# A change to a kernel

A Trainium2 kernel in raw Bass. Each change is traced through the code before it is run; then its result is given, and at the end why.

## The inputs

The reference program's inputs, by name, type and shape:

~~~text
x: float32 [1, 512, 512]
ctx_1024: float32 [1, 8192, 512]
L0_xattn_Wq: float32 [512, 512]
L0_xattn_bq: float32 [512]
L0_xattn_Wk: float32 [512, 512]
L0_xattn_bk: float32 [512]
L0_xattn_Wv: float32 [512, 512]
L0_xattn_bv: float32 [512]
L0_xattn_Wo: float32 [512, 512]
L0_xattn_bo: float32 [512]
L0_attn_W_qkv: float32 [512, 1536]
L0_attn_qn_w: float32 [512]
L0_attn_kn_w: float32 [512]
L0_attn_W_out: float32 [512, 512]
L0_attn_b_out: float32 [512]
L0_ffn_Wr: float32 [512, 8]
L0_ffn_router_bias: float32 [8]
L0_ffn_Wg: float32 [4, 512, 256]
L0_ffn_Wu: float32 [4, 512, 256]
L0_ffn_Wd: float32 [4, 256, 512]
L0_ffn_conv_w: float32 [4, 1, 512]
L0_ffn_conv_b: float32 [512]
~~~

## The kernel

This version passes the check below. Parts that the changes do not touch are left out, as marked.

~~~python
from contextlib import ExitStack
import concourse.bass as bass
from concourse import mybir
ALU = mybir.AluOpType
ACT = mybir.ActivationFunctionType
AX = mybir.AxisListType
F32 = mybir.dt.float32
F32R = mybir.dt.float32r
P = 128
D = 512
C = D // P
T = 512
TT = T // P
# ... lines 14 to 16 left out
TILES = KEYS // P
SB = 16
NSB = TILES // SB
AHEAD = SB + 6
RING = 22
PB = 4
CNB = 3
HALF = T // 2
# ... lines 25 to 35 left out
LEAD = 3
SUB_LEAD = 8
PAIRED = ((NSB - 1) * SB - 2, NSB * SB - 2)
E = 8
EM = 4
HID = 256
IC = HID // P
# ... lines 43 to 49 stand in the diff
PIECE = C * HID
PIECES = [("g", 0), ("u", 0), ("g", 1), ("u", 1), ("d", 0), ("g", 2), ("u", 2), ("d", 1), ("g", 3), ("u", 3),
          ("d", 2), ("d", 3)]
COLS = {}
NCOLS = 0
for _name, _n in (("bq", C), ("bk", C), ("bv", C), ("qn", C), ("conv_b", C), ("conv_w", C * TAPS), ("wr", C * E)):
    COLS[_name] = NCOLS
# ... lines 57 to 63 stand in the diff
        def sem(name):
            return stack.enter_context(nc.semaphore(name))
        bank = stack.enter_context(nc.psum_tensor("bank", [P, 8, 512], F32))
        ident = sb("ident", [P, P])
        cols = sb("cols", [P, NCOLS])
        rows = sb("rows", [P, NROWS])
        xs = sb("xs", [P, TT, D])
# ... lines 71 to 76 left out
        ones = sb("ones", [P, 1])
# ... lines 78 to 80 left out
        def col(name, i):
            a = COLS[name] + i
            return cols[:, a:a + 1]
        def row(name):
            a, b = ROWS[name]
            return rows[:, a:b]
        def at(kib, name, shape, dt=F32):
            size = 4
            for n in shape[1:]:
                size *= n
            assert kib * 1024 + size <= ARENA * 1024
            return nc.alloc_sbuf_tensor_at(name, shape, dt, offset=base + int(kib * 1024))
        def parts(kib, name, shape):
            size = 4
            for n in shape[1:]:
# ... lines 96 to 110 stand in the diff
        ct = [parts(128 + 8 * b, f"ct{b}", [P, C, PK]) for b in range(2)]
        cn = [parts((112, 120, 160)[b], f"cn{b}", [P, 2, D]) for b in range(CNB)]
        ring = at(64, "ring", [P, RING, T])
        ph = [at((0, 2, 4, 176)[b], f"ph{b}", [P, T], F32R) for b in range(PB)]
        pl = [at((6, 8, 10, 178)[b], f"pl{b}", [P, T], F32R) for b in range(PB)]
        top = [at(12 + 2 * b, f"top{b}", [P, T]) for b in range(2)]
        shift_b = [at(108 + 2 * b, f"shift_b{b}", [P, T]) for b in range(2)]
        psum_keys = at(168, "psum_keys", [P, T])
        alpha_b = at(170, "alpha_b", [P, T])
        acc = xn
        small = at(175.5, "small", [P, 11 * TT])
        def stat(n, width=1):
            return small[:, n * TT:(n + width) * TT]
        block_max, run_max, shift_q, key_bias, biased_max, inv_den = (stat(n) for n in range(6))
        kvmask = at(172.5, "kvmask", [P, VW])
# ... lines 126 to 132 stand in the diff
                  "q": at(104, "w2_q_raw", [P, C, D]), "v": at(56, "w2_v_raw", [P, C, D])}
        wout = w2["out"]
        square = at(48, "square", [P, D])
        qs = at(64, "qs", [P, TT, D])
        ks = at(72, "ks", [P, TT, D])
        vs = at(80, "vs", [P, TT, C, VW])
# ... lines 139 to 171 left out
        relu_x = at(56, "relu_x", [P, 2, D])
        hid = [parts(64 + 4 * b, f"hid{b}", [P, T]) for b in range(3)]
        hid_full = [at(76 + 2 * b, f"hid_full{b}", [P, T]) for b in range(2)]
        act_g = [at(80 + 2 * b, f"act_g{b}", [P, T]) for b in range(2)]
        x_loaded = [sem(f"x_loaded{t}") for t in range(TT)]
        cols_loaded = sem("cols_loaded")
# ... lines 178 to 185 stand in the diff
        wq_high = sem("wq_high")
# ... lines 187 to 194 stand in the diff
        w2_high = sem("w2_high")
        w2_ready = sem("w2_ready")
        out_stored = sem("out_stored")
        ident_ready = sem("ident_ready")
        ones_ready = sem("ones_ready")
        pads_ready = sem("pads_ready")
        masks_ready = sem("masks_ready")
        bo_added = sem("bo_added")
# ... lines 203 to 206 left out
        xn_ready = sem("xn_ready")
        xnT_psum = sem("xnT_psum")
        xh_ready = sem("xh_ready")
        xl_ready = sem("xl_ready")
        xf_ready = sem("xf_ready")
        q_psum = sem("q_psum")
        qTh_ready = sem("qTh_ready")
        qTl_ready = sem("qTl_ready")
        qb_step = sem("qb_step")
        wr_high = sem("wr_high")
        wr_ready = sem("wr_ready")
        qk_psum = sem("qk_psum")
        qkh_ready = sem("qkh_ready")
        qkl_ready = sem("qkl_ready")
# ... lines 221 to 241 left out
        pv_done = sem("pv_done")
        acc_added = sem("acc_added")
# ... lines 244 to 254 stand in the diff
        q2_psum = sem("q2_psum")
        k2_psum = sem("k2_psum")
# ... lines 257 to 297 left out
        def products_of(q):
            return (q + 1 + (q in PAIRED)) * C
# ... lines 300 to 325 stand in the diff
                if p == NP + 5:
                    sp.wait_ge(s_done, TILES)
                    sp.dma_start(w2_raw["out"][:], wout_in).then_inc(w2_loaded["out"], 16)
                n = p - AHEAD // 2 + 2
                if 2 <= n < NP:
                    sp.wait_ge(cnl_ready, n - 1)
                    sp.dma_start(raw_n[n % 2][:], ctx_n[n]).then_inc(rawn_loaded[n % 2], 16)
            sp.wait_ge(cnl_ready, NP)
            sp.dma_start(w2_raw["v"][:], wqkv_in[2]).then_inc(w2_loaded["v"], 16)
            sp.wait_ge(exp_done, TILES)
            sp.dma_start(w2_raw["q"][:], wqkv_in[0]).then_inc(w2_loaded["q"], 16)
            sp.wait_ge(pv_done, TILES * C)
            for n in range(2):
                sp.dma_start(piece_raw[n][:], pieces[n]).then_inc(piece_loaded[n], 16)
            for n in range(2, len(PIECES)):
                sp.wait_ge(piece_ready, n - 1)
                sp.dma_start(piece_raw[n % 2][:], pieces[n]).then_inc(piece_loaded[n % 2], 16)
            for t in range(TT):
                sp.wait_ge(out_ready, t + 1)
                sp.dma_start(out[t], xs[:, t, :]).then_inc(out_stored, 16)
            sp.wait_ge(out_stored, 16 * TT)
        @block.gpsimd
        def _(pool):
            pool.memset(ident[:], 0.0).then_inc(ident_ready, 1)
# ... lines 350 to 380 stand in the diff
            made = 2
            for h in range(HG):
# ... lines 383 to 392 left out
            def low_w2(name, h):
                part = slice(2 * h, 2 * h + 2)
                pool.wait_ge(w2_high, 2 * W2_ORDER.index(name) + h + 1)
                pool.tensor_tensor(w2[name][1][:, part, :], w2_raw[name][:, part, :], w2[name][0][:, part, :].bitcast(F32),
                                   ALU.subtract).then_inc(w2_ready, 1)
            for p in range(NP):
                pool.wait_ge(cnh_ready, p + 1)
                pool.tensor_tensor(cn[p % CNB][1][:], raw_n[p % 2][:], cn[p % CNB][0][:].bitcast(F32),
                                   ALU.subtract).then_inc(cnl_ready, 1)
                if 3 <= p % (SB // 2) < 3 + C and p > SB // 2:
                    n, c = p // (SB // 2), p % (SB // 2) - 3
                    pool.wait_ge(alpha_ready, n)
                    pool.wait_ge(acc_added, (n - 1) * C + c + 1)
                    pool.tensor_tensor(acc[:, c, :], acc[:, c, :], alpha_b[:], ALU.mult).then_inc(acc_scaled, 1)
            pool.wait_ge(xl_ready, 2 * TT)
# ... lines 408 to 412 left out
            def split_piece(n):
# ... lines 414 to 416 left out
                pool.tensor_tensor(piece[n][1][:], piece_raw[n % 2][:], piece[n][0][:].bitcast(F32),
                                   ALU.subtract).then_inc(piece_ready, 1)
# ... lines 419 to 425 stand in the diff
            for n in range(4, 8):
                split_piece(n)
# ... lines 428 to 432 left out
            for n in range(10, 12):
                split_piece(n)
# ... lines 435 to 447 stand in the diff
        HEAD_BANKS = (6, 7, 0, 1)
        X2_BANKS = (4, 5, 6, 7)
# ... lines 450 to 453 left out
        def _(act):
            def std_of(n):
                t = n % TT
                act.wait_ge(var_ready, n + 1)
                act.activation(std[:, t:t + 1], var[:, t:t + 1], ACT.Sqrt).then_inc(std_ready, 1)
            def high_xT(n, banks):
                t = n % TT
                act.wait_ge(xnT_psum, n + 1 if n < TT else n + 1 - TT)
                act.copy(xT[0][:, :, t * P:(t + 1) * P],
                         bank[:, banks[t], :].rearrange("p (c t) -> p c t", c=C)).then_inc(xh_ready, 1)
            def apply_of(n):
                t = n % TT
                act.wait_ge(shift_ready, n + 1)
                act.activation(xn[:, t, :], xs[:, t, :], ACT.Identity, bias=shift[:, t:t + 1],
                               scale=rstd[:, t:t + 1]).then_inc(xn_ready, 1)
# ... lines 469 to 490 stand in the diff
                act.wait_ge(rawt_loaded[p % 2], 16 * (p // 2 + 1))
                wait(act, s_done, 2 * p - 2)
                act.copy(ct[p % 2][0][:], raw_t[p % 2][:]).then_inc(cth_ready, 1)
            def high_cn(p):
                act.wait_ge(rawn_loaded[p % 2], 16 * (p // 2 + 1))
                if p >= CNB:
                    act.wait_ge(pv_done, products_of(2 * (p - CNB) + 1))
# ... lines 498 to 519 stand in the diff
            def exponents(q):
# ... lines 521 to 528 stand in the diff
                    act.wait_ge(max_done, TILES)
                act.activation(bank[:, p_bank(q), :], ring[:, q % RING, :], ACT.Exp, scale=SCALE).then_inc(exp_done, 1)
            def spread_shift(n):
                act.wait_ge(shift_psum, n + 1)
                wait(act, sub_done, (n - 1) * SB)
                act.copy(shift_b[n % 2][:], bank[:, MISC, :]).then_inc(shiftb_ready, 1)
            def rescale(n):
                act.wait_ge(alpha_diff, n)
                act.activation(alpha_b[:], alpha_b[:], ACT.Exp, scale=SCALE).then_inc(alpha_ready, 1)
            def high_w2(name, h):
                part = slice(2 * h, 2 * h + 2)
# ... lines 540 to 542 left out
                act.copy(w2[name][0][:, part, :], w2_raw[name][:, part, :]).then_inc(w2_high, 1)
            for s in range(TILES + AHEAD):
# ... lines 545 to 549 left out
                if 0 <= k + LEAD < TILES:
                    exponents(k + LEAD)
# ... lines 552 to 555 left out
                if s % SB == 2 and s > SB and s // SB <= NSB:
# ... lines 557 to 574 stand in the diff
                if t >= 2:
                    high_xT(2 * TT + t - 2, X1_BANKS)
                std_of(TT + t)
                apply_of(TT + t)
# ... lines 579 to 594 left out
            for t in range(TT):
# ... lines 596 to 601 left out
                act.copy(vs[:, t, :, 0:P],
                         bank[:, KQV_BANKS[(3 * t + 2) % 6], :].rearrange("p (c k) -> p c k", c=C)).then_inc(v_ready, 1)
# ... lines 604 to 649 left out
        def _(dve):
# ... lines 651 to 655 left out
            def ln_stats(n):
# ... lines 657 to 659 left out
                dve.tensor_scalar(var[:, t:t + 1], mv[:, t, 1:2], LN_EPS, None, ALU.add).then_inc(var_ready, 1)
            def ln_scale(n):
                t = n % TT
                dve.wait_ge(std_ready, n + 1)
                ln_chain(dve.reciprocal(rstd[:, t:t + 1], std[:, t:t + 1]))
                dve.tensor_scalar(shift[:, t:t + 1], mv[:, t, 0:1], rstd[:, t:t + 1], -1.0, ALU.mult,
                                  ALU.mult).then_inc(shift_ready, 1)
            def low_xT(n, banks):
                t = n % TT
                dve.wait_ge(xh_ready, n + 1)
                dve.tensor_tensor(xT[1][:, :, t * P:(t + 1) * P],
                                  bank[:, banks[t], :].rearrange("p (c t) -> p c t", c=C),
                                  xT[0][:, :, t * P:(t + 1) * P].bitcast(F32), ALU.subtract).then_inc(xl_ready, 1)
# ... lines 673 to 688 stand in the diff
                dve.wait_ge(cth_ready, p + 1)
# ... lines 690 to 722 stand in the diff
            dve.wait_ge(init_done, 2)
            def low_on(c):
                dve.wait_ge(xh_ready, TT + c + 1)
                dve.tensor_tensor(onT[1][:, c, :], acc[:, c, :], onT[0][:, c, :].bitcast(F32),
                                  ALU.subtract).then_inc(xl_ready, 1)
# ... lines 728 to 736 left out
            def new_shift(n):
# ... lines 738 to 741 left out
                dve.tensor_tensor(biased_max[:], block_max[:], key_bias[:], ALU.add).then_inc(top_step, 1)
# ... lines 743 to 746 left out
                dve.tensor_tensor(shift_q[:], run_max[:], key_bias[:], ALU.subtract).then_inc(top_step, 1)
            def shrink(n):
                dve.wait_ge(shiftb_ready, n + 1)
                wait(dve, acc_scaled, (n - 1) * C)
                dve.tensor_tensor(alpha_b[:], shift_b[(n - 1) % 2][:], shift_b[n % 2][:],
                                  ALU.subtract).then_inc(alpha_diff, 1)
            def lower_by_shift(q):
                dve.wait_ge(shiftb_ready, q // SB + 1)
                dve.wait_ge(kept, q + 1)
                dve.tensor_tensor(ring[:, q % RING, :], ring[:, q % RING, :], shift_b[q // SB % 2][:],
                                  ALU.subtract).then_inc(sub_done, 1)
            def low_p(q):
                dve.wait_ge(exp_done, q + 1)
                dve.wait_ge(ph_ready, q + 1)
                if q >= PB:
                    dve.wait_ge(pv_done, products_of(q - PB))
                dve.tensor_tensor(pl[q % PB][:], bank[:, p_bank(q), :], ph[q % PB][:].bitcast(F32),
                                  ALU.subtract).then_inc(pl_ready, 1)
            def add_den(q):
# ... lines 766 to 770 left out
                if q % SB == 0:
                    dve.wait_ge(alpha_ready, n)
                    dve.tensor_tensor(psum_keys[:], psum_keys[:], alpha_b[:], ALU.mult).then_inc(den_step, 1)
                    dve.wait_ge(den_step, n)
                dve.tensor_tensor(psum_keys[:], psum_keys[:], bank[:, p_bank(q), :], ALU.add).then_inc(den_done, 1)
            def add_acc(n, c):
# ... lines 777 to 781 left out
                if n == 0:
                    dve.tensor_copy(acc[:, c, :], bank[:, c, :]).then_inc(acc_added, 1)
                else:
                    dve.wait_ge(acc_scaled, (n - 1) * C + c + 1)
# ... lines 786 to 792 stand in the diff
            lowered = 0
            for s in range(TILES + AHEAD - LEAD + 1):
# ... lines 795 to 808 left out
                if s % SB == 3 and s > 2 * SB and s // SB <= NSB:
# ... lines 810 to 812 left out
            dve.wait_ge(den_psum, 1)
# ... lines 814 to 835 stand in the diff
                ln_stats(TT + t)
                ln_scale(TT + t)
            low_xT(2 * TT + 1, X1_BANKS)
            def over_rms(t, s):
                n = 2 * t + s
                dve.wait_ge(q_ssq, n + 1)
                dve.tensor_scalar(rms[:, t, s:s + 1], ssq[:, t, s:s + 1], 1.0 / D, RMS_EPS, ALU.mult,
                                  ALU.add).then_inc(ms_ready, 1)
                dve.wait_ge(rms_ready, n + 1)
                dve.reciprocal(rrms[:, t, s:s + 1], rms[:, t, s:s + 1]).then_inc(rrms_ready, 1)
            for t in range(TT):
                over_rms(t, 0)
                dve.wait_ge(rrms_ready, 2 * t + 1)
                dve.scalar_tensor_tensor(out=ks[:, t, :], in0=bank[:, KQV_BANKS[3 * t % 6], :], scalar=rrms[:, t, 0:1],
                                         in1=row("kn"), op0=ALU.mult, op1=ALU.mult).then_inc(kw_ready, 1)
# ... lines 851 to 856 left out
            for c in range(C):
                dve.wait_ge(kv_psum, c + 1)
                dve.tensor_tensor(kv[:, c, :], bank[:, KV_BANKS[c], 0:VW], kvmask[:], ALU.mult).then_inc(kv_ready, 1)
# ... lines 860 to 977 left out
            for t in range(TT):
                dve.wait_ge(down_psum, (M - 1) * TT + t + 1)
                wait(dve, xs_added, last_term[t])
                dve.scalar_tensor_tensor(out=xs[:, t, :], in0=bank[:, 4 + t, :], scalar=cw[:, t, EM - 1:EM],
                                         in1=xs[:, t, :], op0=ALU.mult, op1=ALU.add).then_inc(out_ready, 1)
        @block.tensor
        def _(pe):
# ... lines 985 to 988 left out
            def project(dst, lhs, rhs, starts=True, stops=True, cols=slice(0, 512), rows=slice(0, P)):
                n = len(lhs)
                for c in range(n):
                    (a_h, a_l), (b_h, b_l) = lhs[c], rhs[c]
                    for k, (a, b) in enumerate(((a_h, b_h), (a_h, b_l), (a_l, b_h))):
                        ins = pe.matmul(bank[rows, dst, cols], a, b, start=(starts and c == 0 and k == 0),
                                        stop=(stops and c == n - 1 and k == 2))
                return ins
            def cut(w, c, a, b):
                return w[0][:, c, a:b], w[1][:, c, a:b]
            pe.wait_ge(ident_ready, 2)
            def warm(products):
                for n in range(products):
                    pe.matmul(bank[:, 7, 0:P], ident[:], ident[:], start=True, stop=True)
            warm(WARM)
# ... lines 1004 to 1044 stand in the diff
                    ins = pe.matmul(bank[:, dst, :], ct[i // 2 % 2][1][:, c, keys], qk[0][:, c, :], start=False,
                                    stop=(c == C - 1))
# ... lines 1047 to 1054 left out
            def values(q):
                pe.wait_ge(cnl_ready, q // 2 + 1)
                pe.wait_ge(pl_ready, q + 1)
                for c in range(C):
                    if q % SB == 0 and q > 0:
                        pe.wait_ge(acc_added, (q // SB - 1) * C + c + 1)
                    ins = weighted(q, c)
                    ins.then_inc(pv_done, 1)
            def transpose_top(n):
# ... lines 1064 to 1068 left out
                transpose_tile(top[n % 2][:].unsqueeze(1), 0, MISC).then_inc(top_psum, 1)
# ... lines 1070 to 1077 left out
            for s in range(TILES + AHEAD - 2):
                k = s - AHEAD
# ... lines 1080 to 1090 stand in the diff
                    transpose_shift(s // SB - 1)
                if k in PAIRED:
# ... lines 1093 to 1097 left out
                    values(k)
            pe.wait_ge(cnl_ready, NP)
# ... lines 1100 to 1110 stand in the diff
                    pe.wait_ge(shiftb_ready, NSB)
# ... lines 1112 to 1146 stand in the diff
                wait(pe, qrT_ready, t - 1)
                for c in range(C):
                    ins = pe.transpose(bank[:, QT_BANKS[t % 2], c * P:(c + 1) * P], qs[:, t, c * P:(c + 1) * P], ident[:])
                ins.then_inc(qsT_psum, 1)
            pe.wait_ge(w2_ready, 2 * 3)
            for t in range(TT):
                pe.wait_ge(xl_ready, 2 * TT + t + 1)
                for s, (w, done) in enumerate(((w2["k"], k2_psum), (w2["q"], q2_psum), (w2["v"], v2_psum))):
                    n = 3 * t + s
                    if n < 4:
                        pe.wait_ge(x1_ready, n + 1)
                    elif n < 6:
                        pe.wait_ge(xl_ready, 2 * TT + n - 3)
                    if n >= 6:
                        pe.wait_ge((kw_ready, qs_ready, v_ready)[s], t - 1)
                    project(KQV_BANKS[n % 6], [cut(xT, c, t * P, (t + 1) * P) for c in range(C)],
                            [cut(w, c, 0, D) for c in range(C)]).then_inc(done, 1)
                if t < 2:
                    transpose_x1(t + 2)
                if t >= 1:
                    if t == 1:
                        pe.wait_ge(xl_ready, 3 * TT - 1)
                    if t == 2:
                        pe.wait_ge(xl_ready, 3 * TT)
# ... lines 1171 to 1190 left out
                linear(t)
            def transpose_heads(t):
# ... lines 1193 to 1199 stand in the diff
            transpose_heads(1)
            pe.wait_ge(w2_ready, 2 * len(W2_ORDER))
            for t in range(TT):
                pe.wait_ge(xl_ready, 3 * TT + t + 1)
# ... lines 1204 to 1206 left out
                project(HEAD_BANKS[t], [cut(xT, c, t * P, (t + 1) * P) for c in range(C)],
                        [cut(wout, c, 0, D) for c in range(C)]).then_inc(z_psum, 1)
                if t < 2:
                    transpose_heads(t + 2)
            def route():
                pe.wait_ge(xf_ready, 1)
                pe.wait_ge(xl_ready, 5 * TT)
                pe.wait_ge(wr_ready, 1)
                project(4, [cut(wr, c, 0, E) for c in range(C)], [cut(xT, c, 0, T) for c in range(C)],
                        rows=slice(0, E)).then_inc(route_psum, 1)
            def expert(kind, e, chunks):
                return [w[:].rearrange("p (c n) -> p c n", c=chunks) for w in piece[order[kind, e]]]
            def gates(m, part=slice(0, T)):
                e, i = m // IC, m % IC
                pe.wait_ge(xl_ready, 4 * TT + part.stop // P)
# ... lines 1222 to 1279 left out
def kernel(x, ctx_1024, L0_xattn_Wq, L0_xattn_bq, L0_xattn_Wk, L0_xattn_bk, L0_xattn_Wv, L0_xattn_bv, L0_xattn_Wo,
# ... lines 1281 to 1285 left out
    def on_partitions(w):
        w = np.asarray(w)
        return np.ascontiguousarray(w.reshape(-1, P, w.shape[-1]).transpose(1, 0, 2))
# ... lines 1289 to 1291 left out
    wqkv = np.asarray(L0_attn_W_qkv)
    matrices = {"g": L0_ffn_Wg, "u": L0_ffn_Wu, "d": L0_ffn_Wd}
    arrays = {
        "x": np.ascontiguousarray(np.asarray(x)[0].reshape(TT, P, D)),
        "ctx_t": np.ascontiguousarray(ctx.transpose(0, 4, 3, 1, 2).reshape(NP, P, C, PK)),
# ... lines 1297 to 1304 stand in the diff
        "cols_in": np.ascontiguousarray(np.concatenate(
            [column(L0_xattn_bq), column(L0_xattn_bk), column(L0_xattn_bv), column(L0_attn_qn_w),
             column(L0_ffn_conv_b),
             np.asarray(L0_ffn_conv_w).reshape(TAPS, C, P).transpose(2, 1, 0).reshape(P, C * TAPS),
             on_partitions(L0_ffn_Wr).reshape(P, C * E)], axis=1)),
# ... lines 1310 to 1319 left out
~~~

## The check

Each version is built for the chip and then run in the instruction-level simulator with its race detector on. The run must end, and the outputs must be finite and agree with the reference within bounds. A version can fail by a data race, a semaphore race, a deadlock, NaN or inf, wrong values, a read of memory that it has not written, or a refusal by the build. The simulator fills memory that was never written with NaN and refuses most reads of bytes that still belong to an earlier tile. The race detector takes semaphore waits and drains, with what follows from them, as order. Queue order serves between TensorE's matmuls and transposes, except in the row-tile case below; on another engine it does not order a compute instruction's write after an earlier compute instruction's read, whatever the distance. It also counts as data races, when nothing orders them, two engines on one PSUM bank and 32-partition quadrant, reads included; two matmuls from different row tiles of one tiling mode into one bank and quadrant; and two Pool instructions in which different Q7 cores both read or both write the same 16 partitions, the cores being counted from each operand's start partition. A wait on an engine's compute instruction covers its earlier compute instructions. Most reads of SBUF or PSUM bytes last written under another tensor's name are refused, padding included.

## Change 1, to the kernel above

~~~diff
--- before.py
+++ after.py
@@ -43,7 +43,6 @@
 M = EM * IC
 TAPS = 4
 WARM = 10
-KEEP_WARM = 4
 PAD = TAPS - 1
 LOWEST = -3.0e38
 ARENA = 184
@@ -57,7 +56,7 @@
     NCOLS += _n
 ROWS = {"bo": (0, D), "kn": (D, 2 * D), "b_out": (2 * D, 3 * D), "rb": (3 * D, 3 * D + E)}
 NROWS = 3 * D + E
-def perceiver_block(nc, x, ctx_t, ctx_n, wq_t, wk_in, wv_t, wo_t, wqkv_in, wout_in, pieces, cols_in, rows_in, out):
+def perceiver_block(nc, x, ctx_t, ctx_n, wq_t, wk_in, wv_in, wo_t, wqkv_in, wout_in, pieces, cols_in, rows_in, out):
     with ExitStack() as stack:
         def sb(name, shape, dt=F32, on=stack):
             return on.enter_context(nc.sbuf_tensor(name, shape, dt))
@@ -96,15 +95,20 @@
                 size *= n
             return at(kib, name + "_h", shape, F32R), at(kib + size / 1024, name + "_l", shape, F32R)
         xT = parts(0, "xT", [P, C, T])
-        wq = parts(16, "wq", [P, C, D])
-        wk = parts(32, "wk", [P, C, D])
+        wq = parts(32, "wq", [P, C, D])
+        wk = parts(64, "wk", [P, C, D])
+        wv = parts(80, "wv", [P, C, D])
+        wo = parts(96, "wo", [P, C, D])
+        wo_raw = at(16, "wo_raw", [P, C, D])
+        wv_raw = at(24, "wv_raw", [P, C, D])
         wq_raw = at(144, "wq_raw", [P, C, D])
         wk_raw = at(152, "wk_raw", [P, C, D])
         qT = parts(112, "qT", [P, C, T])
         qb = at(164, "qb", [P, C, T])
-        wvo_raw = at(176, "wvo_raw", [P, C, D])
-        wv = parts(16, "wv", [P, C, D])
-        wo = parts(32, "wo", [P, C, D])
+        bv_wo = at(24, "bv_wo", [P, D])
+        bv_term = at(26, "bv_term", [P, D])
+        y_bias = at(28, "y_bias", [P, D])
+        wvo = parts(32, "wvo", [P, C, D])
         qk = parts(144, "qk", [P, C, T])
         raw_t = [at(48 + 4 * b, f"raw_t{b}", [P, C, PK]) for b in range(2)]
         raw_n = [at(56 + 4 * b, f"raw_n{b}", [P, 2, D]) for b in range(2)]
@@ -126,7 +130,6 @@
         lower = at(173.25, "lower", [P, E, E])
         wr = parts(175.6875, "wr", [P, C, E])
         onT = parts(80, "onT", [P, C, T])
-        vT = parts(64, "vT", [P, C, T])
         w2 = {"k": parts(128, "w2_k", [P, C, D]), "out": parts(144, "w2_out", [P, C, D]),
               "q": parts(96, "w2_q", [P, C, D]), "v": parts(112, "w2_v", [P, C, D])}
         w2_raw = {"k": at(48, "w2_k_raw", [P, C, D]), "out": at(152, "w2_out_raw", [P, C, D]),
@@ -178,8 +181,8 @@
         rows_loaded = sem("rows_loaded")
         wq_loaded = [sem(f"wq_loaded{e}") for e in range(C)]
         wk_loaded = sem("wk_loaded")
-        wv_loaded = sem("wv_loaded")
-        wo_loaded = sem("wo_loaded")
+        wv_loaded = [sem(f"wv_loaded{e}") for e in range(C)]
+        wo_loaded = [sem(f"wo_loaded{e}") for e in range(C)]
         piece_loaded = [sem(f"piece_loaded{b}") for b in range(2)]
         piece_high = sem("piece_high")
         piece_ready = sem("piece_ready")
@@ -187,8 +190,19 @@
         wq_ready = sem("wq_ready")
         wk_high = sem("wk_high")
         wk_ready = sem("wk_ready")
-        wvo_high = sem("wvo_high")
-        wvo_ready = sem("wvo_ready")
+        wv_high = sem("wv_high")
+        wv_ready = sem("wv_ready")
+        wo0_high = sem("wo0_high")
+        wo0_ready = sem("wo0_ready")
+        wo_high = sem("wo_high")
+        wo_ready = sem("wo_ready")
+        wvo_psum = sem("wvo_psum")
+        wvoh_ready = sem("wvoh_ready")
+        wvol_ready = sem("wvol_ready")
+        bv_step = sem("bv_step")
+        bv_term_ready = sem("bv_term_ready")
+        bv_psum = sem("bv_psum")
+        y_bias_ready = sem("y_bias_ready")
         rawt_loaded = [sem(f"rawt_loaded{b}") for b in range(2)]
         rawn_loaded = [sem(f"rawn_loaded{b}") for b in range(2)]
         w2_loaded = {name: sem(f"w2_{name}_loaded") for name in W2_ORDER}
@@ -244,11 +258,6 @@
         acc_scaled = sem("acc_scaled")
         den_psum = sem("den_psum")
         inv_ready = sem("inv_ready")
-        inv_psum = sem("inv_psum")
-        invb_ready = sem("invb_ready")
-        v_psum = sem("v_psum")
-        vTh_ready = sem("vTh_ready")
-        vTl_ready = sem("vTl_ready")
         y_psum = sem("y_psum")
         x1_ready = sem("x1_ready")
         bout_added = sem("bout_added")
@@ -300,26 +309,23 @@
         block = stack.enter_context(nc.Block())
         @block.sync
         def _(sp):
-            for t in range(0, TT, 2):
-                for n in range(t, t + 2):
-                    sp.dma_start(xs[:, n, :], x[n]).then_inc(x_loaded[n], 16)
-                for e in range(t, t + 2):
-                    sp.dma_start(wq_raw[:, e, :], wq_t[e]).then_inc(wq_loaded[e], 16)
+            for e in range(C):
+                sp.dma_start(wv_raw[:, e, :], wv_in[e]).then_inc(wv_loaded[e], 16)
+                sp.dma_start(wo_raw[:, e, :], wo_t[e]).then_inc(wo_loaded[e], 16)
+                sp.dma_start(xs[:, e, :], x[e]).then_inc(x_loaded[e], 16)
+            for e in range(C):
+                sp.dma_start(wq_raw[:, e, :], wq_t[e]).then_inc(wq_loaded[e], 16)
             sp.dma_start(cols[:], cols_in).then_inc(cols_loaded, 16)
             sp.dma_start(wk_raw[:], wk_in).then_inc(wk_loaded, 16)
             for b in range(2):
                 sp.dma_start(raw_t[b][:], ctx_t[b]).then_inc(rawt_loaded[b], 16)
             sp.dma_start(rows[:], rows_in.partition_broadcast(P)).then_inc(rows_loaded, 16)
-            sp.dma_start(wvo_raw[:], wv_t).then_inc(wv_loaded, 16)
             for b in range(2):
                 sp.dma_start(raw_n[b][:], ctx_n[b]).then_inc(rawn_loaded[b], 16)
             for p in range(2, NP + AHEAD // 2):
                 if p < NP:
                     sp.wait_ge(ctl_ready, p - 1)
                     sp.dma_start(raw_t[p % 2][:], ctx_t[p]).then_inc(rawt_loaded[p % 2], 16)
-                if p == 6:
-                    sp.wait_ge(wvo_ready, 2)
-                    sp.dma_start(wvo_raw[:], wo_t).then_inc(wo_loaded, 16)
                 if p == NP + 3:
                     sp.wait_ge(ctl_ready, NP)
                     sp.dma_start(w2_raw["k"][:], wqkv_in[1]).then_inc(w2_loaded["k"], 16)
@@ -350,31 +356,40 @@
             pool.wait_ge(ident_ready, 1)
             pool.affine_select(out=ident[:], in_=ident[:], compare_op=ALU.not_equal, fill=1.0, base=0,
                                pattern=[[-1, P]], channel_multiplier=1).then_inc(ident_ready, 1)
+            def split_wo(e):
+                pool.wait_ge(wo_loaded[e], 16)
+                pool.tensor_copy(wo[0][:, e, :], wo_raw[:, e, :]).then_inc(wo_high, 1)
+                pool.wait_ge(wo_high, e)
+                pool.tensor_tensor(wo[1][:, e, :], wo_raw[:, e, :], wo[0][:, e, :].bitcast(F32), ALU.subtract).then_inc(wo_ready, 1)
+            pool.memset(ones[:], 1.0).then_inc(ones_ready, 1)
+            for e in range(1, C):
+                split_wo(e)
             for e in range(C):
                 pool.wait_ge(wq_high, e + 1)
                 pool.tensor_tensor(wq[1][:, e, :], wq_raw[:, e, :], wq[0][:, e, :].bitcast(F32), ALU.subtract).then_inc(wq_ready, 1)
             pool.wait_ge(wk_high, 1)
             pool.tensor_tensor(wk[1][:], wk_raw[:], wk[0][:].bitcast(F32), ALU.subtract).then_inc(wk_ready, 1)
-            pool.memset(ones[:], 1.0).then_inc(ones_ready, 1)
             pool.wait_ge(cols_loaded, 16)
             a = COLS["wr"]
             pool.tensor_copy(wr[0][:].rearrange("p c e -> p (c e)"), cols[:, a:a + C * E]).then_inc(wr_high, 1)
             pool.wait_ge(wr_high, 1)
             pool.tensor_tensor(wr[1][:].rearrange("p c e -> p (c e)"), cols[:, a:a + C * E],
                                wr[0][:].rearrange("p c e -> p (c e)").bitcast(F32), ALU.subtract).then_inc(wr_ready, 1)
-            pool.wait_ge(rows_loaded, 16)
+            pool.wait_ge(wv_ready, C)
+            for e in range(C):
+                dst = bv_term if e else bv_wo
+                if e == 0:
+                    pool.wait_ge(wo_loaded[0], 16)
+                else:
+                    pool.wait_ge(bv_step, 2 * e - 1)
+                pool.tensor_scalar(dst[:], wo_raw[:, e, :], col("bv", e), None, ALU.mult).then_inc(bv_step, 1)
+                if e:
+                    pool.wait_ge(bv_step, 2 * e)
+                    pool.tensor_tensor(bv_wo[:], bv_wo[:], bv_term[:], ALU.add).then_inc(bv_step, 1)
             pool.wait_ge(xn_ready, TT)
-            for t in range(TT):
-                pool.tensor_tensor(xs[:, t, :], xs[:, t, :], row("bo"), ALU.add).then_inc(bo_added, 1)
-            pool.wait_ge(qk_psum, 2 * C)
-            for n, (w, loaded) in enumerate(((wv, wv_loaded), (wo, wo_loaded))):
-                pool.wait_ge(loaded, 16)
-                for h in range(2):
-                    part = slice(2 * h, 2 * h + 2)
-                    pool.tensor_copy(w[0][:, part, :], wvo_raw[:, part, :]).then_inc(wvo_high, 1)
-                    pool.wait_ge(wvo_high, 2 * n + h + 1)
-                    pool.tensor_tensor(w[1][:, part, :], wvo_raw[:, part, :], w[0][:, part, :].bitcast(F32),
-                                       ALU.subtract).then_inc(wvo_ready, 1)
+            pool.wait_ge(y_bias_ready, 1)
+            for t in range(TT):
+                pool.tensor_tensor(xs[:, t, :], xs[:, t, :], y_bias[:], ALU.add).then_inc(bo_added, 1)
             pool.memset(kvmask[:], 0.0).then_inc(masks_ready, 1)
             pool.memset(lower[:], 0.0).then_inc(masks_ready, 1)
             pool.wait_ge(masks_ready, 2)
@@ -419,7 +434,7 @@
             pool.wait_ge(y_psum, TT)
             for n in range(0, 4):
                 split_piece(n)
-            pool.wait_ge(xn_ready, 3 * TT)
+            pool.wait_ge(xn_ready, 2 * TT)
             for t in range(TT):
                 pool.tensor_tensor(xs[:, t, :], xs[:, t, :], row("b_out"), ALU.add).then_inc(bout_added, 1)
             pool.wait_ge(v2_psum, TT)
@@ -435,13 +450,14 @@
         def terms_with(e, t):
             return e * TT + t + 1 + 2 * min(TT, IC * (e + 1))
         XT_BANKS = (0, 1, 2, 3)
-        Q_BANKS = ((4, 5, 6, 7), (0, 1, 2, 3))
+        Q_BANKS = (0, 1, 2, 3)
         S_BANKS = (4, 5)
         MISC = 7
-        V_BANKS = (6, 7, 0, 1)
-        Y_BANKS = (2, 3, 4, 5)
+        WVO_BANKS = (4, 5, 6, 7)
+        BV_BANK = 6
+        Y_BANKS = (4, 5, 2, 3)
         X1_BANKS = (6, 7, 0, 1)
-        KQV_BANKS = (2, 3, 4, 5, 6, 7)
+        KQV_BANKS = (4, 5, 2, 3, 6, 7)
         QT_BANKS = (0, 1)
         KV_BANKS = (2, 3, 4, 5)
         LA_BANKS = (6, 0, 2, 4)
@@ -469,22 +485,31 @@
             def high_wq(e):
                 act.wait_ge(wq_loaded[e], 16)
                 act.copy(wq[0][:, e, :], wq_raw[:, e, :]).then_inc(wq_high, 1)
+            def high_wv(e):
+                act.wait_ge(wv_loaded[e], 16)
+                act.copy(wv[0][:, e, :], wv_raw[:, e, :]).then_inc(wv_high, 1)
+            high_wv(0)
+            act.wait_ge(wo_loaded[0], 16)
+            act.copy(wo[0][:, 0, :], wo_raw[:, 0, :]).then_inc(wo0_high, 1)
             std_of(0)
+            high_wv(1)
             apply_of(0)
-            high_wq(0)
             std_of(1)
+            high_wv(2)
             apply_of(1)
             high_xT(0, XT_BANKS)
             std_of(2)
+            high_wv(3)
+            apply_of(2)
+            high_wq(0)
             high_xT(1, XT_BANKS)
+            std_of(3)
+            apply_of(3)
+            high_xT(2, XT_BANKS)
             high_wq(1)
-            apply_of(2)
-            std_of(3)
+            high_xT(3, XT_BANKS)
             high_wq(2)
-            high_xT(2, XT_BANKS)
-            apply_of(3)
             high_wq(3)
-            high_xT(3, XT_BANKS)
             act.wait_ge(wk_loaded, 16)
             act.copy(wk[0][:], wk_raw[:]).then_inc(wk_high, 1)
             def high_ct(p):
@@ -498,22 +523,18 @@
                 if p == 0:
                     act.wait_ge(init_done, 1)
                 act.copy(cn[p % CNB][0][:], raw_n[p % 2][:]).then_inc(cnh_ready, 1)
-            def high_q(n):
-                c, h = n % C, n // C * HALF
-                act.wait_ge(q_psum, n + 1)
-                act.activation(qT[0][:, c, h:h + HALF], bank[:, Q_BANKS[n // C][c], h:h + HALF], ACT.Identity,
-                               bias=col("bq", c)).then_inc(qTh_ready, 1)
             act.wait_ge(cols_loaded, 16)
-            for n in range(C):
-                high_q(n)
-            for n in range(C):
-                high_q(C + n)
-                if n < 2:
-                    high_ct(n)
-            for n in range(2 * C):
-                c, h = n % C, n // C * HALF
-                act.wait_ge(qk_psum, n + 1)
-                act.copy(qk[0][:, c, h:h + HALF], bank[:, Q_BANKS[n // C][c], h:h + HALF]).then_inc(qkh_ready, 1)
+            for c in range(C):
+                act.wait_ge(q_psum, c + 1)
+                act.activation(qT[0][:, c, :], bank[:, Q_BANKS[c], :], ACT.Identity, bias=col("bq", c)).then_inc(qTh_ready, 1)
+                if c < 2:
+                    high_ct(c)
+            act.wait_ge(wvo_psum, C)
+            for c in range(C):
+                act.copy(wvo[0][:, c, :], bank[:, WVO_BANKS[c], :]).then_inc(wvoh_ready, 1)
+            for c in range(C):
+                act.wait_ge(qk_psum, c + 1)
+                act.copy(qk[0][:, c, :], bank[:, Q_BANKS[c], :]).then_inc(qkh_ready, 1)
             def keep(i):
                 act.wait_ge(s_done, i + 1)
                 act.copy(ring[:, i % RING, :], bank[:, S_BANKS[i % 2], :]).then_inc(kept, 1)
@@ -521,8 +542,6 @@
                 act.wait_ge(sub_done, q + 1)
                 if q >= PB:
                     act.wait_ge(pv_done, products_of(q - PB))
-                if q == PB - 1:
-                    act.wait_ge(wvo_ready, 4)
                 act.activation(ph[q % PB][:], ring[:, q % RING, :], ACT.Exp, scale=SCALE).then_inc(ph_ready, 1)
                 wait(act, den_done, q if p_bank(q) == p_bank(q - 1) else q - 1)
                 if p_bank(q) == S_BANKS[1]:
@@ -557,18 +576,11 @@
                     spread_shift(s // SB - 1)
                 if k in W2_HIGH:
                     high_w2(*W2_HIGH[k])
-            act.wait_ge(inv_psum, 1)
-            act.wait_ge(acc_scaled, (NSB - 1) * C)
-            act.copy(alpha_b[:], bank[:, MISC, :]).then_inc(invb_ready, 1)
             for c in range(C):
-                act.wait_ge(xn_ready, TT + c + 1)
+                act.wait_ge(acc_added, (NSB - 1) * C + c + 1)
                 act.copy(onT[0][:, c, :], acc[:, c, :]).then_inc(xh_ready, 1)
             for h in range(2):
                 high_w2("q", h)
-            for e in range(C):
-                act.wait_ge(v_psum, e + 1)
-                act.activation(vT[0][:, e, :], bank[:, V_BANKS[e], :], ACT.Identity,
-                               bias=col("bv", e)).then_inc(vTh_ready, 1)
             for h in range(2):
                 high_w2("v", h)
             for t in range(TT):
@@ -673,16 +685,25 @@
             def first_stats(t):
                 dve.wait_ge(x_loaded[t], 16)
                 ln_stats(t)
+            def low_wv(e):
+                dve.wait_ge(wv_high, e + 1)
+                dve.tensor_tensor(wv[1][:, e, :], wv_raw[:, e, :], wv[0][:, e, :].bitcast(F32), ALU.subtract).then_inc(wv_ready, 1)
+            low_wv(0)
+            dve.wait_ge(wo0_high, 1)
+            dve.tensor_tensor(wo[1][:, 0, :], wo_raw[:, 0, :], wo[0][:, 0, :].bitcast(F32), ALU.subtract).then_inc(wo0_ready, 1)
             first_stats(0)
             ln_scale(0)
+            low_wv(1)
             first_stats(1)
             ln_scale(1)
+            low_wv(2)
             first_stats(2)
+            ln_scale(2)
             low_xT(0, XT_BANKS)
-            ln_scale(2)
-            low_xT(1, XT_BANKS)
+            low_wv(3)
             first_stats(3)
             ln_scale(3)
+            low_xT(1, XT_BANKS)
             low_xT(2, XT_BANKS)
             low_xT(3, XT_BANKS)
             def low_ct(p):
@@ -690,33 +711,29 @@
                 dve.tensor_tensor(ct[p % 2][1][:], raw_t[p % 2][:], ct[p % 2][0][:].bitcast(F32),
                                   ALU.subtract).then_inc(ctl_ready, 1)
             dve.wait_ge(cols_loaded, 16)
-            def low_q(n):
-                c, h = n % C, n // C * HALF
-                dve.wait_ge(qTh_ready, n + 1)
-                dve.tensor_scalar(qb[:, c, h:h + HALF], bank[:, Q_BANKS[n // C][c], h:h + HALF], col("bq", c),
-                                  col("bk", c), ALU.add, ALU.mult).then_inc(qb_step, 1)
-                dve.scalar_tensor_tensor(out=qT[1][:, c, h:h + HALF], in0=bank[:, Q_BANKS[n // C][c], h:h + HALF],
-                                         scalar=col("bq", c), in1=qT[0][:, c, h:h + HALF].bitcast(F32), op0=ALU.add,
-                                         op1=ALU.subtract).then_inc(qTl_ready, 1)
-            def low_qk(n):
-                c, h = n % C, n // C * HALF
-                dve.wait_ge(qkh_ready, n + 1)
-                dve.tensor_tensor(qk[1][:, c, h:h + HALF], bank[:, Q_BANKS[n // C][c], h:h + HALF],
-                                  qk[0][:, c, h:h + HALF].bitcast(F32), ALU.subtract).then_inc(qkl_ready, 1)
-            for n in range(C):
-                low_q(n)
-            for n in range(C):
-                low_q(C + n)
-                if n < 2:
-                    low_ct(n)
-            low_qk(0)
-            dve.wait_ge(qb_step, 2 * C)
+            for c in range(C):
+                dve.wait_ge(qTh_ready, c + 1)
+                dve.tensor_scalar(qb[:, c, :], bank[:, Q_BANKS[c], :], col("bq", c), col("bk", c), ALU.add,
+                                  ALU.mult).then_inc(qb_step, 1)
+                dve.scalar_tensor_tensor(out=qT[1][:, c, :], in0=bank[:, Q_BANKS[c], :], scalar=col("bq", c),
+                                         in1=qT[0][:, c, :].bitcast(F32), op0=ALU.add, op1=ALU.subtract).then_inc(qTl_ready, 1)
+                if c < 2:
+                    low_ct(c)
+            for c in range(C):
+                dve.wait_ge(wvoh_ready, c + 1)
+                dve.tensor_tensor(wvo[1][:, c, :], bank[:, WVO_BANKS[c], :], wvo[0][:, c, :].bitcast(F32),
+                                  ALU.subtract).then_inc(wvol_ready, 1)
+            dve.wait_ge(qb_step, C)
             dve.tensor_tensor(qb[:, 0:2, :], qb[:, 0:2, :], qb[:, 2:4, :], ALU.add).then_inc(qb_step, 1)
-            low_qk(1)
-            dve.wait_ge(qb_step, 2 * C + 1)
+            dve.wait_ge(qb_step, C + 1)
             dve.tensor_tensor(qb[:, 0, :], qb[:, 0, :], qb[:, 1, :], ALU.add).then_inc(qb_step, 1)
-            for n in range(2, 2 * C):
-                low_qk(n)
+            for c in range(C):
+                dve.wait_ge(qkh_ready, c + 1)
+                dve.tensor_tensor(qk[1][:, c, :], bank[:, Q_BANKS[c], :], qk[0][:, c, :].bitcast(F32),
+                                  ALU.subtract).then_inc(qkl_ready, 1)
+            dve.wait_ge(bv_psum, 1)
+            dve.wait_ge(rows_loaded, 16)
+            dve.tensor_tensor(y_bias[:], row("bo"), bank[:, BV_BANK, :], ALU.add).then_inc(y_bias_ready, 1)
             dve.wait_ge(keyb_psum, 1)
             dve.tensor_copy(key_bias[:], bank[:, MISC, 0:TT]).then_inc(init_done, 1)
             dve.memset(run_max[:], LOWEST).then_inc(init_done, 1)
@@ -786,7 +803,7 @@
                     dve.tensor_tensor(acc[:, c, :], acc[:, c, :], bank[:, c, :], ALU.add).then_inc(acc_added, 1)
             def lowered_by(k):
                 n = (k + LEAD) // SB
-                if n >= NSB - 1 or k + LEAD < 0:
+                if n != NSB - 2 or k + LEAD < 0:
                     return min(k + LEAD + 1, TILES)
                 twice = n * SB + 2 * (k + LEAD - n * SB) + 2
                 return min((n + 1) * SB, max(k + LEAD + 1, min(k + SUB_LEAD, twice)))
@@ -814,22 +831,15 @@
             dve.reciprocal(inv_den[:], bank[:, MISC, 0:TT]).then_inc(inv_ready, 1)
             for c in range(C):
                 add_acc(NSB - 1, c)
-                if c == 0:
-                    dve.wait_ge(invb_ready, 1)
-                dve.wait_ge(acc_added, (NSB - 1) * C + c + 1)
-                dve.tensor_tensor(acc[:, c, :], acc[:, c, :], alpha_b[:], ALU.mult).then_inc(xn_ready, 1)
                 if c > 0:
                     low_on(c - 1)
             low_on(C - 1)
-            for e in range(C):
-                dve.wait_ge(vTh_ready, e + 1)
-                dve.scalar_tensor_tensor(out=vT[1][:, e, :], in0=bank[:, V_BANKS[e], :],
-                                         scalar=col("bv", e), in1=vT[0][:, e, :].bitcast(F32), op0=ALU.add,
-                                         op1=ALU.subtract).then_inc(vTl_ready, 1)
+            dve.wait_ge(inv_ready, 1)
             dve.wait_ge(bo_added, TT)
             for t in range(TT):
                 dve.wait_ge(y_psum, t + 1)
-                dve.tensor_tensor(xs[:, t, :], xs[:, t, :], bank[:, Y_BANKS[t], :], ALU.add).then_inc(x1_ready, 1)
+                dve.scalar_tensor_tensor(out=xs[:, t, :], in0=bank[:, Y_BANKS[t], :], scalar=inv_den[:, t:t + 1],
+                                         in1=xs[:, t, :], op0=ALU.mult, op1=ALU.add).then_inc(x1_ready, 1)
                 if t == 2:
                     low_xT(2 * TT, X1_BANKS)
                 dve.wait_ge(x1_ready, t + 1)
@@ -1004,41 +1014,46 @@
             def transpose_x(t):
                 pe.wait_ge(xn_ready, t + 1)
                 transpose_tile(xn, t, XT_BANKS[t]).then_inc(xnT_psum, 1)
-            def q_half(h, e):
-                pe.wait_ge(xl_ready, 2 * (h + 1))
+            def fold_part(e, c):
+                ins = project(WVO_BANKS[c], [cut(wv, e, c * P, (c + 1) * P)], [cut(wo, e, 0, D)], starts=(e == 0),
+                              stops=(e == C - 1))
+                if e == C - 1:
+                    ins.then_inc(wvo_psum, 1)
+            transposed_at = {(1, 0): 0, (1, 3): 1, (2, 3): 2, (3, 2): 3}
+            for e in range(C):
+                pe.wait_ge(wv_ready, e + 1)
+                if e == 0:
+                    pe.wait_ge(wo0_ready, 1)
+                else:
+                    pe.wait_ge(wo_ready, e)
+                for c in range(C):
+                    fold_part(e, c)
+                    if (e, c) in transposed_at:
+                        transpose_x(transposed_at[e, c])
+            pe.wait_ge(xl_ready, TT)
+            for e in range(C):
                 pe.wait_ge(wq_ready, e + 1)
-                part = slice(h * HALF, (h + 1) * HALF)
-                project(Q_BANKS[h][e], [cut(wq, e, c * P, (c + 1) * P) for c in range(C)],
-                        [cut(xT, c, part.start, part.stop) for c in range(C)], cols=part).then_inc(q_psum, 1)
-            transpose_x(0)
-            warm(KEEP_WARM)
-            transpose_x(1)
-            warm(KEEP_WARM)
-            q_half(0, 0)
-            transpose_x(2)
-            q_half(0, 1)
-            transpose_x(3)
-            q_half(0, 2)
-            q_half(0, 3)
-            for e in range(C):
-                q_half(1, e)
+                project(Q_BANKS[e], [cut(wq, e, c * P, (c + 1) * P) for c in range(C)],
+                        [cut(xT, c, 0, T) for c in range(C)]).then_inc(q_psum, 1)
             pe.wait_ge(wk_ready, 1)
-            for h in range(2):
-                pe.wait_ge(qTl_ready, (h + 1) * C)
-                part = slice(h * HALF, (h + 1) * HALF)
-                for c in range(C):
-                    project(Q_BANKS[h][c], [cut(wk, e, c * P, (c + 1) * P) for e in range(C)],
-                            [cut(qT, e, part.start, part.stop) for e in range(C)], cols=part).then_inc(qk_psum, 1)
+            for c in range(C):
+                for e in range(C):
+                    if c == 0:
+                        pe.wait_ge(qTl_ready, e + 1)
+                    ins = project(Q_BANKS[c], [cut(wk, e, c * P, (c + 1) * P)], [cut(qT, e, 0, T)], starts=(e == 0),
+                                  stops=(e == C - 1))
+                ins.then_inc(qk_psum, 1)
             def scores(i):
                 j = i % 2
                 pe.wait_ge(ctl_ready, i // 2 + 1)
-                if i < 2:
-                    pe.wait_ge(qkl_ready, C + 1)
+                if i == 0:
+                    pe.wait_ge(wvol_ready, C)
+                    pe.wait_ge(qkl_ready, 1)
                 wait(pe, max_done, i - 1)
                 dst = S_BANKS[j]
                 for c in range(C):
                     if i == 0 and c > 0:
-                        pe.wait_ge(qkl_ready, C + c + 1)
+                        pe.wait_ge(qkl_ready, c + 1)
                     keys = slice(j * P, (j + 1) * P)
                     pe.matmul(bank[:, dst, :], ct[i // 2 % 2][0][:, c, keys], qk[0][:, c, :], start=(c == 0), stop=False)
                     pe.matmul(bank[:, dst, :], ct[i // 2 % 2][0][:, c, keys], qk[1][:, c, :], start=False, stop=False)
@@ -1080,11 +1095,15 @@
                 if s < TILES:
                     scores(s)
                 if s == 0:
-                    pe.wait_ge(qb_step, 2 * C + 2)
+                    pe.wait_ge(qb_step, C + 2)
                     pe.wait_ge(ones_ready, 1)
                     for n in range(TT):
                         ins = pe.matmul(bank[:, MISC, n:n + 1], qb[:, 0, n * P:(n + 1) * P], ones[:], start=True, stop=True)
                     ins.then_inc(keyb_psum, 1)
+                if s == 1:
+                    pe.wait_ge(bv_step, 2 * C - 1)
+                    pe.matmul(bank[:, BV_BANK, :], ones[:].to_broadcast([P, P]), bv_wo[:], start=True,
+                              stop=True).then_inc(bv_psum, 1)
                 if s % SB == 0 and s > 0 and s // SB <= NSB:
                     transpose_top(s // SB - 1)
                 if s % SB == 2 and s > SB and s // SB <= NSB:
@@ -1100,11 +1119,6 @@
             pe.wait_ge(pl_ready, TILES)
             for c in range(C):
                 weighted(TILES - 2, c).then_inc(pv_done, 1)
-                if c == 1:
-                    pe.wait_ge(inv_ready, 1)
-                    for t in range(TT):
-                        ins = pe.transpose(bank[:, MISC, t * P:(t + 1) * P], inv_den[:, t:t + 1].to_broadcast([P, P]), ident[:])
-                    ins.then_inc(inv_psum, 1)
                 weighted(TILES - 1, c).then_inc(pv_done, 1)
                 if c == 0:
                     pe.wait_ge(den_done, TILES)
@@ -1112,35 +1126,26 @@
                     for t in range(TT):
                         ins = pe.matmul(bank[:, MISC, t:t + 1], psum_keys[:, t * P:(t + 1) * P], ones[:], start=True, stop=True)
                     ins.then_inc(den_psum, 1)
-            for c in range(C):
-                pe.wait_ge(xl_ready, TT + c + 1)
-                for e in range(C):
-                    if c == 0 and V_BANKS[e] == MISC:
-                        pe.wait_ge(invb_ready, 1)
-                    if c == 0 and V_BANKS[e] < C:
-                        pe.wait_ge(acc_added, (NSB - 1) * C + V_BANKS[e] + 1)
-                    ins = project(V_BANKS[e], [cut(wv, c, e * P, (e + 1) * P)], [cut(onT, c, 0, T)], starts=(c == 0),
-                                  stops=(c == C - 1))
-                    if c == C - 1:
-                        ins.then_inc(v_psum, 1)
             def transpose_x1(t):
-                pe.wait_ge(xn_ready, 2 * TT + t + 1)
+                pe.wait_ge(xn_ready, TT + t + 1)
                 transpose_tile(xn, t, X1_BANKS[t]).then_inc(xnT_psum, 1)
-            def sum_out(t, e):
-                return project(Y_BANKS[t], [cut(vT, e, t * P, (t + 1) * P)], [cut(wo, e, 0, D)], starts=(e == 0),
-                               stops=(e == C - 1))
-            pe.wait_ge(acc_added, NSB * C)
-            pe.wait_ge(vTl_ready, 1)
-            for t in range(TT):
+            def sum_out(t, c):
+                return project(Y_BANKS[t], [cut(onT, c, t * P, (t + 1) * P)], [cut(wvo, c, 0, D)], starts=(c == 0),
+                               stops=(c == C - 1))
+            for t in range(TT):
+                if t == 0:
+                    pe.wait_ge(xl_ready, TT + 1)
+                if Y_BANKS[t] < C:
+                    pe.wait_ge(acc_added, (NSB - 1) * C + Y_BANKS[t] + 1)
                 sum_out(t, 0)
             for t in range(TT):
-                for e in range(1, C):
+                for c in range(1, C):
                     if t == 0:
-                        pe.wait_ge(vTl_ready, e + 1)
-                    ins = sum_out(t, e)
-                    if t == TT - 2 and e == 1:
-                        transpose_x1(0)
+                        pe.wait_ge(xl_ready, TT + c + 1)
+                    ins = sum_out(t, c)
                 ins.then_inc(y_psum, 1)
+                if t == TT - 2:
+                    transpose_x1(0)
             transpose_x1(1)
             def transpose_q(t):
                 pe.wait_ge(qs_ready, t + 1)
@@ -1193,7 +1198,7 @@
                 pe.wait_ge(heads_ready, t + 1)
                 transpose_tile(heads, t, HEAD_BANKS[t]).then_inc(xnT_psum, 1)
             def transpose_x2(t):
-                pe.wait_ge(xn_ready, 3 * TT + t + 1)
+                pe.wait_ge(xn_ready, 2 * TT + t + 1)
                 transpose_tile(xn, t, X2_BANKS[t]).then_inc(xnT_psum, 1)
             transpose_heads(0)
             linear(TT - 1)
@@ -1297,8 +1302,8 @@
         "ctx_n": np.ascontiguousarray(ctx.transpose(0, 2, 1, 3, 4).reshape(NP, P, 2, D)),
         "wq_t": np.ascontiguousarray(np.asarray(L0_xattn_Wq).reshape(C, P, C, P).transpose(0, 3, 2, 1).reshape(C, P, D)),
         "wk_in": on_partitions(L0_xattn_Wk),
-        "wv_t": on_partitions(np.asarray(L0_xattn_Wv).T),
-        "wo_t": on_partitions(np.asarray(L0_xattn_Wo).T),
+        "wv_in": np.ascontiguousarray(np.asarray(L0_xattn_Wv).reshape(C, P, D)),
+        "wo_t": np.ascontiguousarray(np.asarray(L0_xattn_Wo).T.reshape(C, P, D)),
         "wqkv_in": np.stack([on_partitions(wqkv[:, s * D:(s + 1) * D]) for s in range(3)]),
         "wout_in": on_partitions(L0_attn_W_out),
         "pieces": np.stack([on_partitions(np.asarray(matrices[kind])[e]).reshape(P, PIECE) for kind, e in PIECES]),
~~~

### Trace

1. The diff in its order.
- `KEEP_WARM` goes; `wv_t` becomes `wv_in`.
- SBUF: `wq` 32-48 KiB, `wk` 64-80, `wv` 80-96, `wo` 96-112, `wo_raw` 16-24, `wv_raw` 24-32, `bv_wo` 24-26, `bv_term` 26-28, `y_bias` 28-30, `wvo` 32-48. `wvo_raw` and `vT` go.
- Semaphores: `wv_high`, `wv_ready`, `wo0_*`, `wo_high`, `wo_ready`, `wvo_psum`, `wvoh_ready`, `wvol_ready`, `bv_*` and `y_bias_ready` are new; `wv_loaded` and `wo_loaded` become lists; `wvo_high`, `wvo_ready`, `inv_psum`, `invb_ready`, `v_psum`, `vT*` go.
- SP: new load order, one DMA per chunk of `wv`, `wo` and `wq`.
- Pool: splits `wo`, builds `bv_wo`, adds `y_bias`; its later `xn_ready` wait falls to 2*TT.
- Banks: Q 0-3, WVO 4-7, BV 6, Y (4,5,2,3), KQV (4,5,2,3,6,7).
- ACT, DVE: `wv` split, whole-width q and qk, `wvo` split, no scaling of `acc`; `lowered_by` looks ahead only in block NSB-2.
- PE: fold, q, qk, bias row, output straight from `onT` and `wvo`. Host arrays follow.

2. Is the algebra kept? The old `wv_t` was Wv.T, so V = ctx Wv^T + bv. Now `wv_in` puts row e*128+p on partition p, and `fold_part` contracts that index with Wo.T, giving `wvo[d,n]`. `sum_out` contracts d with `onT`. The denominator is per token, and in `Y_BANKS[t]` tokens lie on partitions, so `scalar=inv_den[:, t:t+1]` fits. The bias sits in `xs`, outside that factor. Values agree.

3. Does the start deadlock? ACT: `high_wv(0)`, `wo` chunk 0, `std_of(0)`, `high_wv(1)`, `apply_of(0)`. DVE: `low_wv(0)`, `wo` low, stats 0, `ln_scale(0)`, `low_wv(1)`. `low_wv(1)` needs `wv_high` 2, issued after `std_of(0)`, which needs only stats 0. PE reaches (1,0) with `wv_ready` 2 and `wo_ready` 1, and `transpose_x(0)` needs `xn_ready` 1. ACT's `high_xT(0)` follows `apply_of(1)`. DVE's `low_wv(3)` needs `wv_high` 4, issued after `std_of(2)`, whose variance DVE produced earlier. `transpose_x(3)` at (3,2) needs `wv_ready` 4 and `xn_ready` 4; neither depends on it. No cycle.

4. Counts on Pool. `split_wo(1)` raises `wo_high` to 1 and waits for 1; PE at e waits `wo_ready` e. `bv_step` is 1 after e=0, then 2,3, 4,5, 6,7. The waits 2e-1 are 1,3,5 and 2e are 2,4,6; PE's 2*C-1 is 7. Each `bv_term` rewrite follows the previous add.

5. Bytes in the fold. Pool writes `bv_wo` over `wv_raw` after `wv_ready` 4, which covers DVE's reads and, through `wv_high`, ACT's. `y_bias` is written by DVE after `bv_psum`, which follows the same chain. ACT writes `wvo` over `wq` after `q_psum` 4; PE waited on `wq_ready`, so Pool's reads of `wq[0]` are over. `qk` over `wq_raw`/`wk_raw` follows `q_psum` and `qk_psum`. `ring`, 64-108, covers `wk`, `wv` and part of `wo`; its first `keep` waits `s_done`, after every PE read of them.

6. Banks early on. `warm` and the fold share bank 7 on PE only. Q reuses XT banks after `xl_ready` TT. The first qk matmul into bank 0 waits `qTl_ready` 1, and before bank 1 all four have come. Could scores in bank 4 meet a fold reader? `pe.wait_ge(wvol_ready, C)` closes that for banks 4-7, including key bias in 7 and the bias row in 6. Exponents in bank 6 wait for `sub_done`, later on DVE than the `y_bias` read.

7. Bias row. `ones[:].to_broadcast([P, P])` is a step-0 stationary operand in fp32, the moving operand is one bank wide, and `ones_ready` was awaited at s=0. DVE's `y_bias` has one PSUM input and one SBUF input, which is legal. Pool blocks on `y_bias_ready` before its `cn` work; PE reaches s=1 without any `cn` (`scores(1)` needs `ctl_ready` 1). `qb_step` 4+1+1 = 6 = C+2. No cycle.

8. `lowered_by` outside NSB-2 gives k+LEAD+1. At the end of block NSB-2 the old formula is capped at (NSB-1)*SB and the next value is one more, so it never falls. Exponent q=k+LEAD needs `sub_done` q+1, which is met.

9. The tail. ACT copies `acc` after final `acc_added`, DVE's `low_on` waits `xh_ready`. `onT` lands on ring slots 8-15: `acc_added` follows the products, which followed all exponents. Later `apply_of` overwrites `xn` = `acc` after `shift_ready`, behind `low_on` on DVE. `xn_ready` now totals TT, 2TT, and its waits match.

10. Y banks. Banks 4 and 5 could still have score or exponent readers; PE already waited `den_done` TILES and `pl_ready` TILES. Banks 2 and 3 wait `acc_added` +3 and +4. KQV n=0..3 uses 4,5,2,3, exactly Y's order, so `x1_ready` n+1 suits; n=4,5 are banks 6,7 behind `low_xT`. KV banks 2-5 come after k, q, v of t=2; their waits are left out, but the q bank moves from 3 to 5, a later KV chunk, and the k and v data are needed anyhow.

11. End of the `onT` lifetime. It now lasts to `y_psum`, where it used to end at `v_psum`. `vs` at 80 overlaps it; ACT's printed write waits on v2 products, behind `sum_out` on PE. `high_w2("v")` no longer follows a PE wait, but its target 112-120 is only old `cn`/`qT`, finished by `acc_added`. Is there another early writer of 80-96? The `pads_ready` producer is left out, as are Pool's lines after `pool.wait_ge(xl_ready, 2 * TT)`. If a pad write to `vs` follows `low_w2("v")` there, it would have lost the order that `v_psum` gave through ACT. No printed line shows that. Pool's pieces wait `y_psum` TT.

12. Is y/x1 deadlock-free? `y_psum` 3 is raised before `transpose_x1(0)`, which needs `xn_ready` TT+1 from x1 of tile 0. DVE's `low_xT(2 * TT)` at t=2 waits ACT's copy of that transpose; the fourth `sum_out` follows it on PE without needing DVE. It drains.

13. Weighing: no printed line fails. The riskiest new access is `sum_out`'s late read of `onT`, closed for printed writers by `y_psum` and by the v2 products. The remaining risk is an unseen write to 80-96, which would be a data race. The forecast is a pass.

Verdict before the run: it passes the check (chance of passing: 72 in 100).

### Result

The version passed the check.

## Why change 1 passed

A near version failed with a data race:

~~~text
PsumBankConflict: PSUM bank conflict (core 0): PE WRITE(bank) and the earlier DVE READ(bank) both use PSUM bank 3, partitions 0-31, and nothing orders them: the earlier instruction is DVE instruction #401 and engine PE is only synchronized with DVE instructions through #395.
[cut]
~~~

From that version to this one:

~~~diff
--- before.py
+++ after.py
@@ -458,5 +458,5 @@
         Y_BANKS = (4, 5, 2, 3)
         X1_BANKS = (6, 7, 0, 1)
-        KQV_BANKS = (2, 3, 4, 5, 6, 7)
+        KQV_BANKS = (4, 5, 2, 3, 6, 7)
         QT_BANKS = (0, 1)
         KV_BANKS = (2, 3, 4, 5)
~~~

The weakest place is the handover of the four output banks. DVE evacuates them in the order of `Y_BANKS = (4, 5, 2, 3)`, raising `x1_ready` once per bank, and PE then writes k, q, v products into `KQV_BANKS[n % 6]` after `pe.wait_ge(x1_ready, n + 1)` for n below 4. That wait frees the n-th Y bank, so by that wait alone both tuples must begin alike. With `(4, 5, 2, 3, 6, 7)` they do: n=2 writes bank 2 after three reads, n=3 writes bank 3 after four.

The near version kept `(2, 3, 4, 5, 6, 7)`. Its n=0 went to bank 2, still covered, because PE also waits for `xl_ready` 2*TT+1, raised by `low_xT(2 * TT, X1_BANKS)` after the t=2 read. Its n=1 went to bank 3 with only two `x1_ready` counts, while bank 3 is read at t=3, after that `low_xT`. The message fits: bank 3, PE write against DVE read #401, PE synchronized through #395. It does not name the lines, so the pair is likely the n=1 projection and the t=3 read.

The deciding rule comes from the checker and the message: two engines on one PSUM bank and quadrant need an order. The Trainium skill's PSUM page gives the same collision for the chip. The old kernel had Y banks `(2, 3, 4, 5)`, matching its old KQV order.

The trace in hindsight. The forecast was right. Step 10 decided it: "exactly Y's order, so x1_ready n+1 suits" is the very match the near version lacked. Step 11 rested on left-out lines, the `pads_ready` producer and Pool's lines after `pool.wait_ge(xl_ready, 2 * TT)`; the pass shows that the checker found no unordered write to 80-96 KiB there. The passing version therefore has no such fault under the checker. Step 10 also left the waits before the KV products unseen, and the pass closes that doubt for the checker. Chip behaviour of either version: not run.

To carry over. When a change permutes a tuple of PSUM banks whose release is counted by one semaphore, compare the reader's order with the order in which the next user writes those banks, entry by entry against each wait count. Include waits on other semaphores, since they may cover some entries and leave others open.
